# A change to a kernel

A Trainium2 kernel in raw Bass. Each change is traced through the code before it is run; then its result is given, and at the end why.

## The inputs

From the reference program:

~~~python
kernel_name = 'mk_prb_d1_jaxref_1024_081cb2'
def setup_inputs(seed: int = 0):
    np.random.seed(seed)
    _w = jnp.asarray
    def _L0_attn_setup():
        import jax, jax.numpy as jnp
        import numpy as np
        import math
        B, T, C = (2, 2048, 1024)
        H = 16
        D = C // H
        def alibi_slopes(n_heads):
            start = 2.0 ** (-2.0 ** (-(math.log2(n_heads) - 3)))
            return jnp.asarray([start * start ** i for i in range(n_heads)], dtype=jnp.float32)
        key = jax.random.key(seed)
        ks = jax.random.split(key, 6)
        x = jax.random.normal(ks[0], (B, T, C), dtype=jnp.float32)
        W_attn = jax.random.normal(ks[1], (C, 3 * C), dtype=jnp.float32) * 0.02
        b_attn = jnp.zeros((3 * C,), dtype=jnp.float32)
        W_proj = jax.random.normal(ks[2], (C, C), dtype=jnp.float32) * 0.02
        b_proj = jnp.zeros((C,), dtype=jnp.float32)
        temperature = jnp.ones((1,), dtype=jnp.float32) * 2.0
        return {'x': x, 'W_attn': W_attn, 'b_attn': b_attn, 'W_proj': W_proj, 'b_proj': b_proj, 'temperature': temperature}
    _L0_attn_in = _L0_attn_setup()
    def _L0_ffn_setup():
        import jax, jax.numpy as jnp
        import numpy as np
        DIM = 1024
        HIDDEN = 3072
        SCALE = 1.0 / 127.0
        def _dequant(w_int, dtype):
            return w_int.astype(dtype) * jnp.asarray(SCALE, dtype)
        key = jax.random.key(seed)
        k_x, k_g, k_u, k_d = jax.random.split(key, 4)
        x = jax.random.normal(k_x, (4, 2048, DIM), dtype=jnp.float32)
        w_gate = jax.random.randint(k_g, (HIDDEN, DIM), -127, 128, dtype=jnp.int32)
        w_up = jax.random.randint(k_u, (HIDDEN, DIM), -127, 128, dtype=jnp.int32)
        w_down = jax.random.randint(k_d, (DIM, HIDDEN), -127, 128, dtype=jnp.int32)
        return {'x': x, 'w_gate': w_gate, 'w_up': w_up, 'w_down': w_down}
    _L0_ffn_in = _L0_ffn_setup()
    _d = {
        "L0_attn_x": _L0_attn_in["x"],
        "L0_attn_W_attn": _L0_attn_in["W_attn"],
        "L0_attn_b_attn": _L0_attn_in["b_attn"],
        "L0_attn_W_proj": _L0_attn_in["W_proj"],
        "L0_attn_b_proj": _L0_attn_in["b_proj"],
        "L0_attn_temperature": _L0_attn_in["temperature"],
        "L0_ffn_w_gate": _L0_ffn_in["w_gate"],
        "L0_ffn_w_up": _L0_ffn_in["w_up"],
        "L0_ffn_w_down": _L0_ffn_in["w_down"],
    }
    _x0 = _d["L0_attn_x"]
    _d["L0_attn_x"] = jax.random.normal(jax.random.fold_in(jax.random.key(seed), 1), (8, 2048, 1024), dtype=_x0.dtype)
    del _x0
    return _d
~~~

## The kernel

This version passes the check below. Parts that the changes do not touch are left out, as marked.

~~~python
import contextlib
import math
import numpy as np
import ml_dtypes
import concourse.bass as bass
import concourse.mybir as mybir
from concourse.bass_utils import run_bass_kernel_spmd
from concourse.alu_op_type import AluOpType
F32 = mybir.dt.float32
BF16 = mybir.dt.bfloat16
I32 = mybir.dt.int32
AF = mybir.ActivationFunctionType
AX = mybir.AxisListType
BF = ml_dtypes.bfloat16
C = 1024
H = 16
HID = 3072
DC = C // 128
HCN = HID // 128
HCP = HCN // 2
NHP = H // 2
KS = 67
KT = 98
VW = 65
NPT = 8
# ... lines 26 to 39 stand in the diff
    for n in range(4 * H):
        b = n % 4
        for i in range(4):
            for c in range(b):
# ... lines 44 to 56 left out
def attention_plan(sg, tg):
# ... lines 58 to 70 left out
    while n_yt < 4 * NHP:
        k = len(steps)
        S, T, A, M = [], None, [], None
# ... lines 74 to 81 left out
        if t < len(tg) and m_at.get(tg[t][0], k) + 2 <= k:
            T = t
# ... lines 84 to 104 left out
        if qk_half:
            M = ("qk", qk, 1)
            qk, qk_half = qk + 1, 0
            misc_free = k + 2
        elif k >= misc_free:
            if todo_m and (scum >= m_from[todo_m[0]][0] or s == len(sg)) and k >= m_from[todo_m[0]][1]:
                n = todo_m.pop(0)
                m_at[n] = k
                M = ("m", n, 0)
                misc_free = k + 2
            elif qk < 8 * (NHP - 1) and scum >= 68 * (qk // 8) + 24 + 5 * (qk % 8):
                M = ("qk", qk, 0)
                qk_half = 1
            elif todo_y and k >= y_at[todo_y[0]]:
                n = todo_y.pop(0)
                M = ("yt", n, 0)
# ... lines 121 to 124 left out
def build_program(T):
    NT = T // 128
    NTB = T // 512
    nc = bass.Bass("TRN2", target_bir_lowering=False)
    def din(name, shape, dt):
# ... lines 130 to 138 stand in the diff
    wg_r = din("wg_r", [HCP, 128, 2048], I32)
    wu_r = din("wu_r", [HCP, 128, 2048], I32)
    wd_r = din("wd_r", [HCP, 128, 2048], I32)
    ident = din("ident", [128, 128], BF16)
# ... lines 143 to 149 stand in the diff
    st = contextlib.ExitStack()
    with st:
        E = st.enter_context
        sem = {s: E(nc.semaphore(s)) for s in SEMS}
        def sb(stack, name, shape, dt):
            return stack.enter_context(nc.sbuf_tensor(name, shape, dt))
# ... lines 156 to 164 stand in the diff
        eps_s = sb(st, "eps_s", [128, 1], F32)
        cvec_s = sb(st, "cvec_s", [128, 1], F32)
        cbq_s = sb(st, "cbq_s", [128, 8], F32)
        nm = [sb(st, f"nm{i}", [128, 4 * KT], BF16) for i in range(2)]
        with contextlib.ExitStack() as s6:
            hb1 = sb(s6, "hb1", [128, HCN * 512], BF16)
        xnT = sb(st, "xnT", [128, DC * T], BF16)
        wgbuf = [sb(st, f"wgbuf{i}", [128, 2048], BF16) for i in range(2)]
        wubuf = [sb(st, f"wubuf{i}", [128, 2048], BF16) for i in range(2)]
        wpj_b = sb(st, "wpj_b", [128, DC * C], BF16)
        with contextlib.ExitStack() as s0:
            xstage = [sb(s0, f"xstage{i}", [128, C], F32) for i in range(4)]
            wv_b = sb(s0, "wv_b", [128, DC * C], BF16)
        YT = sb(st, "YT", [128, NHP * T], BF16)
        with contextlib.ExitStack() as s1:
            Vt = sb(s1, "Vt", [128, NT * H * VW], BF16)
            with contextlib.ExitStack() as s2:
                xn_st = [sb(s2, f"xn_st{i}", [128, C], BF16) for i in range(4)]
                st6 = [sb(s2, f"st6_{i}", [128, 12], F32) for i in range(4)]
# ... lines 184 to 191 stand in the diff
            th_s = [sb(s1, f"th_s{i}", [128, 512], F32) for i in range(2)]
            gh_s = [sb(s1, f"gh_s{i}", [128, 512], BF16) for i in range(2)]
            hst = [sb(s1, f"hst{i}", [128, 512], BF16) for i in range(4)]
            cm = sb(s1, "cm", [128, 32], F32)
# ... lines 196 to 201 left out
            for p in range(2):
                qx.append([sb(s1, f"qx{p}{j}", [128, T], BF16) for j in range(2)])
                kx.append([sb(s1, f"kx{p}{j}", [128, T], BF16) for j in range(2)])
        with contextlib.ExitStack() as s3:
# ... lines 206 to 212 stand in the diff
            ps_t = s4.enter_context(nc.psum_tensor("ps_t", [128, 1024], F32))
            ps_y = s4.enter_context(nc.psum_tensor("ps_y", [128, 512], F32))
            ps_m = s4.enter_context(nc.psum_tensor("ps_m", [128, 512], F32))
            ps_gu = s4.enter_context(nc.psum_tensor("ps_gu", [128, 1024], F32))
        with contextlib.ExitStack() as s5:
            ps_dn = s5.enter_context(nc.psum_tensor("ps_dn", [128, 2048], F32))
        block = E(nc.Block())
        sg = score_groups()
        tg = key_groups()
        steps = attention_plan(sg, tg)
        NU = 4 * H
        S0 = [sum(1 for g in sg if g[0] < n) for n in range(NU + 1)]
# ... lines 225 to 230 stand in the diff
                         and x[3][1] % 8 == 7 and x[3][2]]
        xT3 = xnT.rearrange("p (d t) -> p d t", d=DC)
        m_users = [("a_k", 4)]
        def m_free(n):
# ... lines 235 to 257 left out
        def _(e):
            def shift(p, tc, k_not_q):
                par = p % 2
                if k_not_q:
                    e.wait_ge(sem["a_k"], 4 * p + tc + 1)
                else:
                    e.wait_ge(sem["v_q"], 4 * p + tc + 1)
                for j in range(2):
                    e.dma_start(out=(kx if k_not_q else qx)[par][j][0:64, tc * 512:(tc + 1) * 512],
                                in_=(kst if k_not_q else qst)[64 * j:64 * j + 64, tc * 512:(tc + 1) * 512]
                                ).then_inc(sem[f"l_h{par}{tc}"], 16)
            def pair_slopes(p):
                for j in range(2):
# ... lines 271 to 286 stand in the diff
                shift(0, tc, True)
            for k, (_, t, _, M) in enumerate(steps):
                if M is not None and M[0] == "qk" and M[2]:
                    p, u = M[1] // 8 + 1, M[1] % 8
                    if u == 0:
                        if p >= 2:
                            e.wait_ge(sem["p_t"], pair_done(p - 2))
# ... lines 294 to 297 left out
                if t == pair_done(NHP - 2):
                    e.wait_ge(sem["p_t"], pair_done(NHP - 2))
                    e.wait_ge(sem["p_qk"], 8 * NHP)
                    for tc in range(NTB):
                        e.wait_ge(sem[f"l_h1{tc}"], (96 if tc == 0 else 64) * (NHP // 2))
                    e.wait_ge(sem["s_wd"], 16 * HCP)
                    for j in range(8):
                        e.dma_start(out=wdres[:, j * 2048:(j + 1) * 2048], in_=wd_sc[j, :, :]).then_inc(
                            sem["l_wd"], 16)
            e.wait_ge(sem["p_t"], len(tg))
            for j in range(8, HCP):
                e.dma_start(out=wdres[:, j * 2048:(j + 1) * 2048], in_=wd_sc[j, :, :]).then_inc(
# ... lines 310 to 320 stand in the diff
                e.dma_start(out=hb[tb % 2][:, :], in_=h_sc[tb, :, :]).then_inc(sem[f"l_hb{tb % 2}"], 16)
        @block.gpsimd
        def _(e):
            def cast_qk(p):
                e.dma_start(out=wqk_b[p % 2][:, :], in_=wqk_r[p, :, :]).then_inc(sem[f"l_wq{p % 2}"], 16)
# ... lines 326 to 342 stand in the diff
                    e.memset(kx[q][j][64:96, :], 0.0).then_inc(sem["g_set"], 1)
                    e.wait_ge(sem["g_set"], k + 2)
                    e.memset(kx[q][j][96:98, :], 1.0).then_inc(sem["g_set"], 1)
            e.wait_ge(sem["v_xn"], NT - 4)
# ... lines 347 to 349 left out
            e.dma_start(out=wpj_b[:, :], in_=wproj_r[:, :]).then_inc(sem["l_wp"], 16)
            def silu(f):
                e.wait_ge(sem["a_th"], f + 1)
                e.tensor_scalar(th_s[f % 2][:, :], th_s[f % 2][:, :], 1.0, 1.0, AluOpType.add,
                                AluOpType.mult).then_inc(sem["g_th"], 1)
                e.wait_ge(sem["g_th"], f + 1)
                e.wait_ge(sem["a_g"], f + 1)
                if f >= 2:
                    e.wait_ge(sem["v_h"], f - 1)
                e.tensor_tensor(gs_s[f % 2][:, :], th_s[f % 2][:, :], gh_s[f % 2][:, :],
                                AluOpType.mult).then_inc(sem["g_s"], 1)
            for f in range(NF):
                silu(f)
                if f % 8 == 0 and f:
                    k = f // 8 - 1
                    if k + 2 < HCP:
                        e.wait_ge(sem["p_u"], 8 * (k + 1))
                        cast_gu(k + 2)
                for p in range(2, NHP):
                    if f == qk_free[p - 2]:
                        e.wait_ge(sem["p_qk"], 8 * (p - 1))
# ... lines 371 to 375 left out
                            e.dma_start(out=wd_sc[2 * k + j, :, :], in_=wd_r[2 * k + j, :, :]).then_inc(
                                sem["s_wd"], 16)
            e.wait_ge(sem["p_av"], len(tg))
            for tt in range(2):
# ... lines 380 to 393 stand in the diff
                e.wait_ge(sem["p_qk"], 8 * p + 2 * tc + 1)
                if p:
                    e.wait_ge(sem[f"l_h{(p - 1) % 2}{tc}"], (96 if tc == 0 else 64) * ((p - 1) // 2 + 1))
                e.tensor_scalar(qst[:, tc * 512:(tc + 1) * 512], ps_m[:, :], cvec_s[:, :],
                                cbq_s[:, p:p + 1], AluOpType.mult, AluOpType.add).then_inc(sem["v_q"], 1)
# ... lines 399 to 415 stand in the diff
                    e.wait_ge(sem[f"l_x{b}"], 16 * (i // 4 + 1))
                    for k in range(2):
                        e.bn_stats(st6[b][:, 6 * k:6 * k + 6], xstage[b][:, k * 512:(k + 1) * 512]).then_inc(
                            sem["v_ln"], 1)
                    e.wait_ge(sem["v_ln"], 4 * i + 1 if i else 2)
                    e.bn_aggr(mv[b][:, :], st6[b][:, :]).then_inc(sem["v_ln"], 1)
                if i:
                    b = (i - 1) % 4
                    e.wait_ge(sem["a_sd"], i)
                    e.reciprocal(rs[b][:, :], sd[b][:, :]).then_inc(sem["v_ln"], 1)
                    e.wait_ge(sem["v_ln"], 4 * i + (3 if i < NT else 0))
                    if i > 4:
# ... lines 428 to 447 stand in the diff
            evac_q(0, NTB - 1)
            y_due = []
            n_qk = 4
            for k, (S, _, A, M) in enumerate(steps):
                for n in y_due:
# ... lines 453 to 455 left out
                    e.wait_ge(sem["p_av"], T0[n + 1])
                    e.reciprocal(rc[:, par * 4:par * 4 + 4].unsqueeze(2), y3[:, :, 64:65]).then_inc(
                        sem["v_rc"], 1)
                    e.wait_ge(sem["v_rc"], n + 1)
                    if p and j == 0:
                        e.wait_ge(sem["p_yt"], 4 * (p - 1) + b + 1)
# ... lines 462 to 465 left out
                        AluOpType.mult, AluOpType.mult).then_inc(sem["v_y"], 1)
                y_due = [tg[a][0] for a in A if T0[tg[a][0] + 1] == a + 1]
                for s in S:
# ... lines 469 to 471 left out
                    e.wait_ge(sem["p_s"], s + 1)
                    e.tensor_reduce(cm[:, c0:c0 + 1], ps_s[:, s % 2 * 512:s % 2 * 512 + w], AX.X,
                                    AluOpType.max, negate=True).then_inc(sem["v_mx"], 1)
                    if S0[n + 1] == s + 1:
# ... lines 476 to 479 left out
                        e.wait_ge(sem["v_mx"], s + 1)
                        if n == 0:
                            e.wait_ge(sem["v_t"], 1)
                        if b:
                            e.tensor_reduce(f3, c3[:, :, 0:b + 1], AX.X, AluOpType.min).then_inc(
                                sem["v_mc"], 1)
                            src = f3
                            c += 1
                            e.wait_ge(sem["v_mc"], c)
                        else:
                            src = c3[:, :, 0:1]
                        if n >= 2:
                            e.wait_ge(sem["p_m"], n - 1)
                        e.tensor_copy(n3[:, :, 96:97], src).then_inc(sem["v_mc"], 1)
                        e.wait_ge(sem["v_mc"], c + 1)
                        e.tensor_tensor(n3[:, :, 97:98], src, n3[:, :, 96:97], AluOpType.subtract).then_inc(
                            sem["v_mc"], 1)
                if M is not None and M[0] == "qk" and M[2] and M[1] % 2 == 0:
                    evac_q(M[1] // 8 + 1, M[1] % 8 // 2)
                for f in units_ended(k, 15):
                    gate_times_up(f)
# ... lines 501 to 511 stand in the diff
                                           xres[tt % 2][:, half * 512:(half + 1) * 512],
                                           AluOpType.mult, AluOpType.add).then_inc(sem["v_out"], 1)
        @block.scalar
        def _(e):
            def evac_k(p, tc):
                e.wait_ge(sem["p_qk"], 8 * p + 2 * tc + 2)
                if p:
                    e.wait_ge(sem[f"l_h{(p - 1) % 2}{tc}"], (96 if tc == 0 else 64) * ((p - 1) // 2 + 1))
                e.activation(kst[:, tc * 512:(tc + 1) * 512], (ps_m if p else ps_y)[:, :], AF.Identity,
                             bias=bqk_s[:, 8 + p:9 + p]).then_inc(sem["a_k"], 1)
            def tanh_gate(f):
                e.wait_ge(sem["p_g"], f + 1)
                if f >= 2:
                    e.wait_ge(sem["g_s"], f - 1)
                e.activation(th_s[f % 2][:, :], ps_gu[:, 0:512], AF.Tanh, scale=0.5 / 127.0).then_inc(
# ... lines 527 to 545 stand in the diff
                    k = i - 2
                    e.wait_ge(sem["p_xT"], k + 1)
# ... lines 548 to 564 stand in the diff
            for k, (_, t, _, M) in enumerate(steps):
                if t is not None:
                    n, pieces = tg[t]
                    w = sum(x[3] for x in pieces)
                    e.wait_ge(sem["p_t"], t + 1)
                    if t >= NPT:
                        e.wait_ge(sem["p_av"], t - NPT + 1)
                    e.activation(pt[t % NPT][:, 0:w], ps_t[:, t % 2 * 512:t % 2 * 512 + w], AF.Exp).then_inc(
                        sem["a_e"], 1)
# ... lines 574 to 577 left out
                if M[0] == "m":
                    n = M[1]
                    h, b = n // 4, n % 4
                    e.wait_ge(sem["p_m"], n + 1)
                    e.activation(qx[h // 2 % 2][h % 2][96:98, b * 512:(b + 1) * 512], ps_m[96:98, :],
                                 AF.Copy).then_inc(sem["a_m"], 1)
                elif M[0] == "yt":
# ... lines 585 to 587 left out
                    e.wait_ge(sem["p_yt"], n_yt)
                    e.activation(YT[:, p * T + b * 512:p * T + (b + 1) * 512], ps_m[:, :], AF.Copy).then_inc(
                        sem["a_yt"], 1)
                elif M[2] and M[1] % 2:
# ... lines 592 to 597 stand in the diff
                f0 = (u % 2) * 128
                tc = u // 2
                for dc in dcs:
                    mm = e.matmul(ps[:, :], wqk_b[p % 2][:, f0 + dc * 256:f0 + dc * 256 + 128],
                                  xnT[:, dc * T + tc * 512:dc * T + (tc + 1) * 512],
                                  start=(dc == 0), stop=(dc == DC - 1))
                return mm
# ... lines 605 to 611 stand in the diff
                        e.wait_ge(sem["a_g"], f)
# ... lines 613 to 619 stand in the diff
                    if r == 7:
# ... lines 621 to 629 stand in the diff
                    if i >= 2:
                        e.wait_ge(sem["a_xe"], i - 1)
                    for dc in range(DC):
                        mm = e.matmul((ps_gu if i % 2 else ps_s)[:, dc * 128:dc * 128 + 128],
# ... lines 634 to 671 stand in the diff
                mid = m0 + (FM[k] - m0 + 1) // 2
                if t is not None:
                    n, pieces = tg[t]
                    h, b = n // 4, n % 4
                    q_, k_ = qx[h // 2 % 2][h % 2], kx[h // 2 % 2][h % 2]
                    c0 = t % 2 * 512
                    if t >= 2:
                        e.wait_ge(sem["a_e"], t - 1)
                    if T0[n] == t:
                        e.wait_ge(sem["a_m"], n + 1)
                    for x, (kt, i0, off, w) in enumerate(pieces):
                        last = x == len(pieces) - 1
                        diag = kt >= 4 * b
                        mm = e.matmul(ps_t[:, c0 + off:c0 + off + w], k_[0:KT, kt * 128:(kt + 1) * 128],
                                      q_[0:KT, b * 512 + i0 * 128:(b + 1) * 512],
                                      start=(x == 0), stop=(last and not diag))
                        if diag:
                            mm = e.matmul(ps_t[:, c0 + off:c0 + off + 128], ident_s[:, :], mask_s[:, 128:256],
                                          start=False, stop=last)
                    mm.then_inc(sem["p_t"], 1)
                gate_up(m0, mid)
                for s in S:
# ... lines 694 to 697 left out
                    r0 = s % 2 * 512
                    if s >= 2:
                        e.wait_ge(sem["v_mx"], s - 1)
# ... lines 701 to 703 left out
                    mm = e.matmul(ps_s[:, r0:r0 + w], q_[0:KS, b * 512 + i * 128:b * 512 + (i + 1) * 128],
                                  k_[0:KS, c0:c0 + w], start=True, stop=not diag)
                    if diag:
                        mm = e.matmul(ps_s[:, r0 + w - 128:r0 + w], ident_s[:, :], mask_s[:, 0:128],
                                      start=False, stop=True)
                    mm.then_inc(sem["p_s"], 1)
                gate_up(mid, FM[k])
                for a in A:
                    n, pieces = tg[a]
                    h = n // 4
                    e.wait_ge(sem["a_e"], a + 1)
                    if T0[n] == a and n:
                        e.wait_ge(sem["v_y"], n)
                    for x, (kt, i0, off, w) in enumerate(pieces):
                        for i in range(i0, 4):
                            c0 = off + (i - i0) * 128
                            mm = e.matmul(ps_y[:, i * VW:(i + 1) * VW], pt[a % NPT][:, c0:c0 + 128],
# ... lines 721 to 723 left out
                    mm.then_inc(sem["p_av"], 1)
# ... lines 725 to 728 left out
                if M[0] == "m":
                    n = M[1]
                    e.wait_ge(sem["v_mc"], MC0[n + 1])
                    for i in range(4):
                        mm = e.matmul(ps_m[0:KT, i * 128:(i + 1) * 128], nm[n % 2][:, i * KT:(i + 1) * KT],
                                      ident_s[:, :], start=(i == 0), stop=(i == 3))
                    mm.then_inc(sem["p_m"], 1)
                    n_m += 1
                elif M[0] == "yt":
                    n = M[1]
                    e.wait_ge(sem["v_y"], n + 1)
                    for i in range(4):
                        mm = e.matmul(ps_m[:, i * 128:(i + 1) * 128], ysb[n % 4][:, i * 128:(i + 1) * 128],
                                      ident_s[:, :], start=(i == 0), stop=(i == 3))
                    mm.then_inc(sem["p_yt"], 1)
                    n_m += 1
                elif M[2] == 0:
                    if M[1] % 8 == 0:
                        p = M[1] // 8 + 1
                        e.wait_ge(sem[f"l_wq{p % 2}"], 16 * (p // 2 + 1))
                    q_or_k(M[1] // 8 + 1, M[1] % 8, ps_m, range(0, 4))
                else:
# ... lines 751 to 785 stand in the diff
    start = 2.0 ** (-(2.0 ** -(math.log2(H) - 3)))
    slopes = np.array([start * start ** i for i in range(H)], dtype=np.float32)
    rest = slopes.astype(np.float64)[:, None] * np.arange(T, dtype=np.float64)[None, :]
    parts = []
    for _ in range(3):
        parts.append(rest.astype(np.float32).astype(BF))
        rest = rest - parts[-1].astype(np.float64)
    i = np.arange(128)
    masks = np.zeros((128, 256), dtype=np.float32)
    masks[:, 0:128][i[None, :] > i[:, None]] = -1e38
    masks[:, 128:256][i[:, None] > i[None, :]] = -1e38
    return {
        "ident": np.eye(128, dtype=BF),
# ... lines 799 to 805 stand in the diff
    wgr = np.ascontiguousarray(
        wg.reshape(HCP, 2, 128, DC, 128).transpose(0, 4, 1, 3, 2).reshape(HCP, 128, 2048))
    wur = np.ascontiguousarray(
        wu.reshape(HCP, 2, 128, DC, 128).transpose(0, 4, 1, 3, 2).reshape(HCP, 128, 2048))
    wdr = np.ascontiguousarray(
        wd.T.reshape(HCP, 2, 128, C).transpose(0, 2, 1, 3).reshape(HCP, 128, 2048))
    wqk = W_attn[:, :2 * C].reshape(DC, 128, 2, NHP, 128).transpose(3, 1, 0, 2, 4).reshape(NHP, 128, 2048)
# ... lines 813 to 821 stand in the diff
        "wg_r": wgr,
        "wu_r": wur,
        "wd_r": wdr,
# ... lines 825 to 827 left out
def kernel(L0_attn_x, L0_attn_W_attn, L0_attn_b_attn, L0_attn_W_proj,
           L0_attn_b_proj, L0_attn_temperature, L0_ffn_w_gate, L0_ffn_w_up,
           L0_ffn_w_down):
    T = int(L0_attn_x.shape[1])
    x = np.ascontiguousarray(np.asarray(L0_attn_x, dtype=np.float32))
    W_attn = np.asarray(L0_attn_W_attn, dtype=np.float32)
    b_attn = np.asarray(L0_attn_b_attn, dtype=np.float32)
# ... lines 835 to 845 left out
~~~

## The check

Each version is built for the chip and then run in the instruction-level simulator with its race detector on. The run must end, and the outputs must be finite and agree with the reference within bounds. A version can fail by a data race, a semaphore race, a deadlock, NaN or inf, wrong values, a read of memory that it has not written, or a refusal by the build. The simulator fills memory that was never written with NaN and refuses most reads of bytes that still belong to an earlier tile.

## Change 1, to the kernel above

~~~diff
--- before.py
+++ after.py
@@ -26,14 +26,14 @@
 LEAD = 22.0
 NF_ATT = 88
 SEMS = (
-    "l_const", "l_x0", "l_x1", "l_x2", "l_x3", "l_bv", "l_wv", "l_wq0", "l_wq1",
+    "l_id", "l_const", "l_x0", "l_x1", "l_x2", "l_x3", "l_bv", "l_wv0", "l_wv1", "l_bp", "l_wq0", "l_wq1",
     "l_h00", "l_h01", "l_h02", "l_h03", "l_h10", "l_h11", "l_h12", "l_h13",
     "l_gu0", "l_gu1", "s_wd", "l_wd", "l_wp", "s_h0", "s_h1", "s_h2", "s_h3",
     "l_hb0", "l_hb1", "l_xr0", "l_xr1", "s_out0", "s_out1",
-    "g_set", "g_th", "g_s",
-    "v_t", "v_bp", "v_cbq", "v_ln", "v_xn", "v_q", "v_mx", "v_mc", "v_rc", "v_y", "v_h", "v_out",
-    "a_c", "a_sd", "a_xe", "a_v", "a_k", "a_m", "a_e", "a_yt", "a_th", "a_g",
-    "p_c", "p_xT", "p_v", "p_qk", "p_s", "p_m", "p_t", "p_av", "p_yt", "p_g", "p_u", "p_d",
+    "g_set", "g_th", "g_s", "g_xr",
+    "v_t", "v_cbq", "v_ln", "v_xn", "v_q", "v_mx", "v_mc", "v_rc", "v_y", "v_h", "v_out",
+    "a_c", "a_sd", "a_xe", "a_v", "a_k", "a_m", "a_e", "a_yt", "a_th", "a_g", "a_b",
+    "p_c", "p_xT", "p_v", "p_qk", "p_s", "p_m", "p_t", "p_av", "p_yt", "p_g", "p_u", "p_b", "p_d", "p_dl",
 )
 def score_groups():
     out = []
@@ -130,9 +130,9 @@
         return nc.dram_tensor(name, shape, dt, kind="ExternalInput").ap()
     xin = din("xin", [T, C], F32)
     wqk_r = din("wqk_r", [NHP, 128, 2048], F32)
-    wv_r = din("wv_r", [128, DC * C], F32)
+    wv_r = din("wv_r", [2, 128, DC * 512], F32)
     battn_qk = din("battn_qk", [128, 16], F32)
-    battn_v = din("battn_v", [1, C], F32)
+    battn_v = din("battn_v", [128, DC], F32)
     wproj_r = din("wproj_r", [128, DC * C], F32)
     bproj = din("bproj", [1, C], F32)
     temp = din("temp", [1, 1], F32)
@@ -143,7 +143,6 @@
     masks = din("masks", [128, 256], BF16)
     slopes = din("slopes", [H, 3, T], BF16)
     ones_f = din("ones_f", [1, 128], F32)
-    ones_b = din("ones_b", [33, 128], BF16)
     out_d = nc.dram_tensor("out", [T, C], F32, kind="ExternalOutput").ap()
     h_sc = nc.dram_tensor("h_sc", [NTB, 128, HCN * 512], BF16, kind="Internal").ap()
     wd_sc = nc.dram_tensor("wd_sc", [HCP, 128, 2048], BF16, kind="Internal").ap()
@@ -156,9 +155,8 @@
         ident_s = sb(st, "ident_s", [128, 128], BF16)
         mask_s = sb(st, "mask_s", [128, 256], BF16)
         onesf_s = sb(st, "onesf_s", [1, 128], F32)
-        onesb_s = sb(st, "onesb_s", [33, 128], BF16)
         bqk_s = sb(st, "bqk_s", [128, 16], F32)
-        bpj_b = sb(st, "bpj_b", [33, C], BF16)
+        bv_b = sb(st, "bv_b", [128, DC], BF16)
         temp_s = sb(st, "temp_s", [1, 1], F32)
         t8_s = sb(st, "t8_s", [1, 1], F32)
         c11_s = sb(st, "c11_s", [1, 1], F32)
@@ -184,8 +182,6 @@
                 mv = [sb(s2, f"mv{i}", [128, 2], F32) for i in range(4)]
                 sd = [sb(s2, f"sd{i}", [128, 1], F32) for i in range(4)]
                 rs = [sb(s2, f"rs{i}", [128, 1], F32) for i in range(4)]
-                bv_b = sb(s2, "bv_b", [1, C], BF16)
-                bpj_f = sb(s2, "bpj_f", [1, C], F32)
             pt = [sb(s1, f"pt{i}", [128, 512], BF16) for i in range(NPT)]
             ysb = [sb(s1, f"ysb{i}", [128, 512], BF16) for i in range(4)]
             gs_s = [sb(s1, f"gs_s{i}", [128, 512], BF16) for i in range(2)]
@@ -206,7 +202,9 @@
             hb0 = sb(s3, "hb0", [128, HCN * 512], BF16)
             xres = [sb(s3, f"xres{i}", [128, C], F32) for i in range(2)]
             outsb = [sb(s3, f"outsb{i}", [128, C], F32) for i in range(2)]
-            pad = sb(s3, "pad", [128, (33280 + 24 * 1024 + 192 - 40 * 1024) // 4], F32)
+            bpj_f = sb(s3, "bpj_f", [1, C], F32)
+            bias_b = sb(s3, "bias_b", [128, C], F32)
+            pad = sb(s3, "pad", [128, (33280 + 24 * 1024 + 192 - 48 * 1024) // 4], F32)
             wdres = sb(s3, "wdres", [128, HCP * 2048], BF16)
         with contextlib.ExitStack() as s4:
             ps_s = s4.enter_context(nc.psum_tensor("ps_s", [128, 1024], F32))
@@ -225,6 +223,13 @@
         T0 = [sum(1 for g in tg if g[0] < n) for n in range(NU + 1)]
         MC0 = [sum(3 if m % 4 else 2 for m in range(n)) for n in range(NU + 1)]
         NF = NTB * HCN
+        def gu_of(f):
+            return (f // 4, f % 4) if f < NF_ATT else (f // 8 * 2 + f % 2, f % 8 // 2)
+        v_at = {i: [(i - 1, 0)] for i in range(1, 5)}
+        v_at[4] += [(tt, 1) for tt in range(4)]
+        for i in range(5, NT + 1):
+            v_at[i] = [(i - 1, 0), (i - 1, 1)]
+        V0 = {i: sum(len(v_at[k]) for k in v_at if k < i) for i in range(NT + 3)}
         FM = [NF_ATT * 16 * (k + 1) // len(steps) for k in range(len(steps))]
         hb = [hb0, hb1]
         qk_free = [4] + [FM[k] // 16 + 1 for k, x in enumerate(steps) if x[3] is not None and x[3][0] == "qk"
@@ -271,16 +276,16 @@
                     e.dma_start(out=kx[p % 2][j][64:67, :], in_=slopes[2 * p + j, :, :]).then_inc(
                         sem[f"l_h{p % 2}0"], 16)
             def store_h(f):
-                tb, hc = f % 4, f // 4
+                hc, tb = gu_of(f)
                 e.wait_ge(sem["v_h"], f + 1)
-                e.dma_start(out=h_sc[tb, :, hc * 512:(hc + 1) * 512], in_=hst[tb][:, :]).then_inc(
+                e.dma_start(out=h_sc[tb, :, hc * 512:(hc + 1) * 512], in_=hst[f % 4][:, :]).then_inc(
                     sem[f"s_h{tb}"], 16)
             for i in range(NT):
                 if i >= 4:
                     e.wait_ge(sem["v_xn"], i - 3)
                 e.dma_start(out=xstage[i % 4][:, :], in_=xin[i * 128:(i + 1) * 128, :]).then_inc(
                     sem[f"l_x{i % 4}"], 16)
-            e.wait_ge(sem["g_set"], 14)
+            e.wait_ge(sem["g_set"], 13)
             pair_slopes(0)
             for tc in range(NTB):
                 shift(0, tc, False)
@@ -310,11 +315,15 @@
                     sem["l_wd"], 16)
             for f in range(NF_ATT, NF):
                 store_h(f)
-            for tb in range(NTB):
+                if f == NF_ATT + 1:
+                    e.wait_ge(sem["s_h0"], 16 * HCN)
+                    e.wait_ge(sem["p_av"], len(tg))
+                    e.wait_ge(sem["p_yt"], 4 * NHP)
+                    e.dma_start(out=hb0[:, :], in_=h_sc[0, :, :]).then_inc(sem["l_hb0"], 16)
+                    e.dma_start(out=bpj_f[:, :], in_=bproj[:, :]).then_inc(sem["l_bp"], 16)
+            for tb in range(1, NTB):
                 e.wait_ge(sem[f"s_h{tb}"], 16 * HCN)
-                if tb == 0:
-                    e.wait_ge(sem["p_av"], len(tg))
-                elif tb == 1:
+                if tb == 1:
                     e.wait_ge(sem["p_u"], NF)
                 else:
                     e.wait_ge(sem["p_d"], 4 * (tb - 1))
@@ -326,17 +335,18 @@
             def cast_gu(j):
                 e.dma_start(out=wgbuf[j % 2][:, :], in_=wg_r[j, :, :]).then_inc(sem[f"l_gu{j % 2}"], 16)
                 e.dma_start(out=wubuf[j % 2][:, :], in_=wu_r[j, :, :]).then_inc(sem[f"l_gu{j % 2}"], 16)
-            e.dma_start(out=bv_b[0:1, :], in_=battn_v[:, :]).then_inc(sem["l_bv"], 16)
-            for d in range(4):
-                e.dma_start(out=wv_b[:, d * 2048:(d + 1) * 2048],
-                            in_=wv_r[:, d * 2048:(d + 1) * 2048]).then_inc(sem["l_wv"], 16)
-            cast_qk(0)
+            e.dma_start(out=bv_b[:, :], in_=battn_v[:, :]).then_inc(sem["l_bv"], 16)
             e.memset(Vt.rearrange("p (g d) -> p g d", d=VW)[:, :, 64:65], 1.0).then_inc(sem["g_set"], 1)
-            e.wait_ge(sem["g_set"], 1)
-            e.memset(bpj_b[:, :], 0.0).then_inc(sem["g_set"], 1)
+            e.wait_ge(sem["l_x0"], 16)
+            e.wait_ge(sem["l_x1"], 16)
+            for half in range(2):
+                e.dma_start(out=wv_b[:, half * 4096:(half + 1) * 4096], in_=wv_r[half, :, :]).then_inc(
+                    sem[f"l_wv{half}"], 16)
+                if half == 0:
+                    cast_qk(0)
             for q in range(2):
                 for j in range(2):
-                    k = 2 + 3 * (2 * q + j)
+                    k = 1 + 3 * (2 * q + j)
                     e.wait_ge(sem["g_set"], k)
                     e.memset(qx[q][j][64:96, :], 1.0).then_inc(sem["g_set"], 1)
                     e.wait_ge(sem["g_set"], k + 1)
@@ -380,14 +390,15 @@
                 e.dma_start(out=xres[tt][:, :], in_=xin[tt * 128:(tt + 1) * 128, :]).then_inc(
                     sem[f"l_xr{tt}"], 16)
             for tt in range(NT):
-                e.wait_ge(sem["v_out"], 2 * tt + 2)
-                e.dma_start(out=out_d[tt * 128:(tt + 1) * 128, :], in_=outsb[tt % 2][:, :]).then_inc(
-                    sem[f"s_out{tt % 2}"], 16)
-                if tt + 2 < NT:
-                    e.dma_start(out=xres[tt % 2][:, :], in_=xin[(tt + 2) * 128:(tt + 3) * 128, :]).then_inc(
+                if tt >= 2:
+                    e.wait_ge(sem["v_out"], 2 * (tt - 1))
+                    e.dma_start(out=xres[tt % 2][:, :], in_=xin[tt * 128:(tt + 1) * 128, :]).then_inc(
                         sem[f"l_xr{tt % 2}"], 16)
-            e.wait_ge(sem["s_out0"], 16 * NT // 2)
-            e.wait_ge(sem["s_out1"], 16 * NT // 2)
+                if tt == 0:
+                    e.wait_ge(sem["a_b"], 2)
+                e.wait_ge(sem[f"l_xr{tt % 2}"], 16 * (tt // 2 + 1))
+                e.tensor_tensor(xres[tt % 2][:, :], xres[tt % 2][:, :], bias_b[:, :], AluOpType.add).then_inc(
+                    sem["g_xr"], 1)
         @block.vector
         def _(e):
             def evac_q(p, tc):
@@ -399,17 +410,15 @@
             def gate_times_up(f):
                 e.wait_ge(sem["g_s"], f + 1)
                 e.wait_ge(sem["p_u"], f + 1)
-                if f >= 4:
+                if f >= NF_ATT + 4:
+                    e.wait_ge(sem[f"s_h{gu_of(f - 4)[1]}"], 16 * HCN)
+                elif f >= 4:
                     e.wait_ge(sem[f"s_h{f % 4}"], 16 * (f // 4))
                 e.scalar_tensor_tensor(hst[f % 4][:, :], ps_gu[:, 512:1024], 1.0 / 127.0, gs_s[f % 2][:, :],
                                        AluOpType.mult, AluOpType.mult).then_inc(sem["v_h"], 1)
             e.memset(eps_s[:, :], 1e-5)
             e.memset(nm[0][:, :], 0.0)
             e.memset(nm[1][:, :], 0.0).then_inc(sem["v_t"], 1)
-            e.wait_ge(sem["l_const"], 16 * 7)
-            e.tensor_scalar(t8_s[0:1, :], temp_s[0:1, :], 8.0, None, AluOpType.mult).then_inc(sem["v_t"], 1)
-            e.wait_ge(sem["v_t"], 2)
-            e.reciprocal(c11_s[0:1, :], t8_s[0:1, :]).then_inc(sem["v_t"], 1)
             for i in range(NT + 1):
                 if i < NT:
                     b = i % 4
@@ -428,20 +437,16 @@
                         e.wait_ge(sem["p_xT"], i - 4)
                     e.tensor_scalar(xn_st[b][:, :], xstage[b][:, :], mv[b][:, 0:1], rs[b][:, :],
                                     AluOpType.subtract, AluOpType.mult).then_inc(sem["v_xn"], 1)
-                if i == 2:
+                if i == 1:
+                    e.wait_ge(sem["l_const"], 16 * 4)
+                    e.tensor_scalar(t8_s[0:1, :], temp_s[0:1, :], 8.0, None, AluOpType.mult).then_inc(
+                        sem["v_t"], 1)
+                    e.wait_ge(sem["v_t"], 2)
+                    e.reciprocal(c11_s[0:1, :], t8_s[0:1, :]).then_inc(sem["v_t"], 1)
+                if i == 5:
                     e.wait_ge(sem["a_c"], 1)
                     e.tensor_scalar(cbq_s[:, :], bqk_s[:, 0:8], cvec_s[:, :], None, AluOpType.mult).then_inc(
                         sem["v_cbq"], 1)
-                    e.wait_ge(sem["g_set"], 2)
-                    e.tensor_scalar(bpj_f[0:1, :], bpj_f[0:1, :], 127.0, None, AluOpType.mult).then_inc(
-                        sem["v_bp"], 1)
-                    e.wait_ge(sem["v_bp"], 1)
-                    e.tensor_copy(bpj_b[0:1, :], bpj_f[0:1, :]).then_inc(sem["v_bp"], 1)
-                    e.wait_ge(sem["v_bp"], 2)
-                    e.tensor_tensor(bpj_f[0:1, :], bpj_f[0:1, :], bpj_b[0:1, :], AluOpType.subtract).then_inc(
-                        sem["v_bp"], 1)
-                    e.wait_ge(sem["v_bp"], 3)
-                    e.tensor_copy(bpj_b[32:33, :], bpj_f[0:1, :]).then_inc(sem["v_bp"], 1)
                     e.wait_ge(sem["v_cbq"], 1)
                 if i >= 6 and i % 4 == 2:
                     evac_q(0, i // 4 - 1)
@@ -501,11 +506,14 @@
             for f in range(NF_ATT, NF):
                 gate_times_up(f)
             for tt in range(NT):
-                e.wait_ge(sem["p_d"], tt + 1)
-                e.wait_ge(sem[f"l_xr{tt % 2}"], 16 * (tt // 2 + 1))
+                e.wait_ge(sem["g_xr"], tt + 1)
                 if tt >= 2:
                     e.wait_ge(sem[f"s_out{tt % 2}"], 16 * (tt // 2))
                 for half in range(2):
+                    if tt == NT - 1 and half == 0:
+                        e.wait_ge(sem["p_dl"], 1)
+                    else:
+                        e.wait_ge(sem["p_d"], tt + 1)
                     bk = (tt % 2) * 2 + half
                     e.scalar_tensor_tensor(outsb[tt % 2][:, half * 512:(half + 1) * 512],
                                            ps_dn[:, bk * 512:(bk + 1) * 512], 1.0 / 127.0,
@@ -527,19 +535,18 @@
                     sem["a_th"], 1)
                 e.activation(gh_s[f % 2][:, :], ps_gu[:, 0:512], AF.Copy, scale=0.5 / 127.0).then_inc(
                     sem["a_g"], 1)
-            for dst, src in ((ident_s[:, :], ident[:, :]), (mask_s[:, :], masks[:, :]),
-                             (onesf_s[:, :], ones_f[:, :]), (onesb_s[:, :], ones_b[:, :]),
-                             (bqk_s[:, :], battn_qk[:, :]), (temp_s[:, :], temp[:, :]),
-                             (bpj_f[:, :], bproj[:, :])):
+            e.dma_start(out=ident_s[:, :], in_=ident[:, :]).then_inc(sem["l_id"], 16)
+            for dst, src in ((onesf_s[:, :], ones_f[:, :]), (temp_s[:, :], temp[:, :]),
+                             (bqk_s[:, :], battn_qk[:, :]), (mask_s[:, :], masks[:, :])):
                 e.dma_start(out=dst, in_=src).then_inc(sem["l_const"], 16)
-            e.wait_ge(sem["l_const"], 16 * 7)
+            e.wait_ge(sem["v_t"], 1)
             V3 = Vt.rearrange("p (g d) -> p g d", d=VW)
             for i in range(NT + 3):
                 if i < NT:
                     b = i % 4
                     e.wait_ge(sem["v_ln"], 4 * i + 2 if i else 3)
                     e.activation(sd[b][:, :], mv[b][:, 1:2], AF.Sqrt, bias=eps_s[:, :]).then_inc(sem["a_sd"], 1)
-                if i == 0:
+                if i == 4:
                     e.wait_ge(sem["p_c"], 1)
                     e.activation(cvec_s[:, :], ps_m[:, 0:1], AF.Copy).then_inc(sem["a_c"], 1)
                 if 2 <= i < NT + 2:
@@ -548,17 +555,17 @@
                     e.activation(xT3[:, :, k * 128:(k + 1) * 128],
                                  (ps_gu if k % 2 else ps_s).rearrange("p (d t) -> p d t", d=DC),
                                  AF.Copy).then_inc(sem["a_xe"], 1)
-                if i >= 3:
-                    tt = i - 3
-                    for half in range(2):
-                        n = 2 * tt + half
-                        e.wait_ge(sem["p_v"], n + 1)
-                        if n == 0:
-                            e.wait_ge(sem["g_set"], 1)
-                        e.activation(V3[:, tt * H + half * 8:tt * H + half * 8 + 8, 0:64],
-                                     ps_t[:, n % 2 * 512:n % 2 * 512 + 512].rearrange("p (g d) -> p g d", d=64),
-                                     AF.Copy).then_inc(sem["a_v"], 1)
-                if i >= 7 and i % 4 == 3:
+                for x, (tt, half) in enumerate(v_at.get(i - 2, [])):
+                    n = V0[i - 2] + x
+                    e.wait_ge(sem["p_v"], n + 1)
+                    if n == 0:
+                        e.wait_ge(sem["g_set"], 1)
+                    e.activation(V3[:, tt * H + half * 8:tt * H + half * 8 + 8, 0:64],
+                                 ps_t[:, n % 2 * 512:n % 2 * 512 + 512].rearrange("p (g d) -> p g d", d=64),
+                                 AF.Copy).then_inc(sem["a_v"], 1)
+                    if i == 6 and x == 0:
+                        evac_k(0, 0)
+                if i >= 11 and i % 4 == 3:
                     evac_k(0, i // 4 - 1)
             evac_k(0, NTB - 1)
             n_yt = 0
@@ -592,6 +599,24 @@
                     evac_k(M[1] // 8 + 1, M[1] % 8 // 2)
             for f in range(NF_ATT, NF):
                 tanh_gate(f)
+            e.wait_ge(sem["v_h"], NF)
+            for half in range(2):
+                e.wait_ge(sem["p_b"], half + 1)
+                e.activation(bias_b[:, half * 512:(half + 1) * 512], (ps_m if half else ps_y)[:, :],
+                             AF.Copy).then_inc(sem["a_b"], 1)
+            for tt in range(NT):
+                if tt < NT - 1:
+                    e.wait_ge(sem["v_out"], 2 * tt + 2)
+                    e.dma_start(out=out_d[tt * 128:(tt + 1) * 128, :], in_=outsb[tt % 2][:, :]).then_inc(
+                        sem[f"s_out{tt % 2}"], 16)
+                    continue
+                for half in range(2):
+                    e.wait_ge(sem["v_out"], 2 * tt + half + 1)
+                    e.dma_start(out=out_d[tt * 128:(tt + 1) * 128, half * 512:(half + 1) * 512],
+                                in_=outsb[tt % 2][:, half * 512:(half + 1) * 512]).then_inc(
+                                    sem[f"s_out{tt % 2}"], 16)
+            e.wait_ge(sem["s_out0"], 16 * NT // 2)
+            e.wait_ge(sem["s_out1"], 16 * (NT // 2 + 1))
         @block.tensor
         def _(e):
             def q_or_k(p, u, ps, dcs):
@@ -605,7 +630,8 @@
             def gate_up(m0, m1):
                 for m in range(m0, m1):
                     f, r = divmod(m, 16)
-                    j, tb, dc = f // 8, f % 4, r % 8
+                    j, dc = f // 8, r % 8
+                    hc, tb = gu_of(f)
                     if r == 0 and f % 8 == 0:
                         e.wait_ge(sem[f"l_gu{j % 2}"], 32 * (j // 2 + 1))
                     if r == 0 and f:
@@ -613,7 +639,7 @@
                     if r == 8 and f:
                         e.wait_ge(sem["v_h"], f)
                     w = wubuf[j % 2] if r >= 8 else wgbuf[j % 2]
-                    w0 = f // 4 % 2 * 1024 + dc * 128
+                    w0 = hc % 2 * 1024 + dc * 128
                     mm = e.matmul(ps_gu[:, r // 8 * 512:r // 8 * 512 + 512], w[:, w0:w0 + 128],
                                   xnT[:, dc * T + tb * 512:dc * T + tb * 512 + 512],
                                   start=(dc == 0), stop=(dc == DC - 1))
@@ -621,9 +647,7 @@
                         mm.then_inc(sem["p_g"], 1)
                     if r == 15:
                         mm.then_inc(sem["p_u"], 1)
-            e.wait_ge(sem["l_const"], 16 * 7)
-            e.wait_ge(sem["v_t"], 3)
-            e.matmul(ps_m[:, 0:1], onesf_s[0:1, :], c11_s[0:1, :], start=True, stop=True).then_inc(sem["p_c"], 1)
+            e.wait_ge(sem["l_id"], 16)
             for i in range(NT + 2):
                 if i < NT:
                     e.wait_ge(sem["v_xn"], i + 1)
@@ -634,38 +658,41 @@
                                       xn_st[i % 4][:, dc * 128:(dc + 1) * 128], ident_s[:, :],
                                       start=(dc % 4 == 0), stop=(dc % 4 == 3))
                     mm.then_inc(sem["p_xT"], 1)
-                if 1 <= i <= NT:
-                    tt = i - 1
+                if i == 3:
+                    e.wait_ge(sem["v_t"], 3)
+                    e.wait_ge(sem["l_const"], 16 * 4)
+                    e.matmul(ps_m[:, 0:1], onesf_s[0:1, :], c11_s[0:1, :], start=True, stop=True).then_inc(
+                        sem["p_c"], 1)
+                for x, (tt, half) in enumerate(v_at.get(i, [])):
+                    n = V0[i] + x
                     e.wait_ge(sem["a_xe"], tt + 1)
                     if i == 1:
-                        e.wait_ge(sem["l_wv"], 64)
-                        e.wait_ge(sem["l_bv"], 16)
-                    for half in range(2):
-                        n = 2 * tt + half
-                        if n >= 2:
-                            e.wait_ge(sem["a_v"], n - 1)
-                        for dc in range(DC):
-                            e.matmul(ps_t[:, n % 2 * 512:n % 2 * 512 + 512],
-                                     xnT[:, dc * T + tt * 128:dc * T + (tt + 1) * 128],
-                                     wv_b[:, dc * C + half * 512:dc * C + half * 512 + 512],
-                                     start=(dc == 0), stop=False)
-                        e.matmul(ps_t[:, n % 2 * 512:n % 2 * 512 + 512], onesb_s[0:1, :],
-                                 bv_b[0:1, half * 512:half * 512 + 512], start=False, stop=True).then_inc(
-                                     sem["p_v"], 1)
-                if i >= 5 and i % 4 == 1:
-                    tc = i // 4 - 1
-                    if tc == 0:
+                        e.wait_ge(sem["l_wv0"], 16)
+                    if i == 4 and x == 1:
+                        e.wait_ge(sem["a_xe"], 4)
                         e.wait_ge(sem["l_wq0"], 16)
                         e.wait_ge(sem["a_c"], 1)
-                    else:
-                        e.wait_ge(sem["v_q"], tc)
-                        e.wait_ge(sem["a_k"], tc)
+                        q_or_k(0, 0, ps_m, range(DC)).then_inc(sem["p_qk"], 1)
+                        q_or_k(0, 1, ps_y, range(DC)).then_inc(sem["p_qk"], 1)
+                        e.wait_ge(sem["l_wv1"], 16)
+                    if n >= 2:
+                        e.wait_ge(sem["a_v"], n - 1)
+                    for dc in range(DC):
+                        mm = e.matmul(ps_t[:, n % 2 * 512:n % 2 * 512 + 512],
+                                      xnT[:, dc * T + tt * 128:dc * T + (tt + 1) * 128],
+                                      wv_b[:, half * 4096 + dc * 512:half * 4096 + dc * 512 + 512],
+                                      start=(dc == 0), stop=(dc == DC - 1))
+                    mm.then_inc(sem["p_v"], 1)
+                if i >= 9 and i % 4 == 1:
+                    tc = i // 4 - 1
+                    e.wait_ge(sem["v_q"], tc)
+                    e.wait_ge(sem["a_k"], tc)
                     q_or_k(0, 2 * tc, ps_m, range(DC)).then_inc(sem["p_qk"], 1)
                     q_or_k(0, 2 * tc + 1, ps_y, range(DC)).then_inc(sem["p_qk"], 1)
             e.wait_ge(sem["v_q"], NTB)
             e.wait_ge(sem["a_k"], NTB)
             e.wait_ge(sem["a_v"], 2 * NT)
-            e.wait_ge(sem["g_set"], 14)
+            e.wait_ge(sem["g_set"], 13)
             n_m = 0
             for k, (S, t, A, M) in enumerate(steps):
                 m0 = FM[k - 1] if k else 0
@@ -751,35 +778,52 @@
                     q_or_k(M[1] // 8 + 1, M[1] % 8, ps_m, range(4, 8)).then_inc(sem["p_qk"], 1)
                     n_m += 1
             gate_up(NF_ATT * 16, NF * 16)
+            e.wait_ge(sem["a_yt"], 4 * NHP)
+            e.wait_ge(sem["l_wp"], 16)
+            e.wait_ge(sem["l_bv"], 16)
+            e.wait_ge(sem["l_bp"], 16)
+            for half in range(2):
+                ps = ps_m if half else ps_y
+                for cc in range(DC):
+                    e.matmul(ps[:, :], bv_b[:, cc:cc + 1].broadcast_to([128, 128]),
+                             wpj_b[:, cc * C + half * 512:cc * C + half * 512 + 512], start=(cc == 0),
+                             stop=False)
+                e.matmul(ps[:, :], onesf_s[0:1, :], bpj_f[0:1, half * 512:half * 512 + 512], start=False,
+                         stop=True).then_inc(sem["p_b"], 1)
             e.wait_ge(sem["v_mx"], len(sg))
             e.wait_ge(sem["a_e"], len(tg))
-            e.wait_ge(sem["a_yt"], 4 * NHP)
-            e.wait_ge(sem["l_wp"], 16)
-            e.wait_ge(sem["v_bp"], 4)
+            def out_part(tt, kind, half, last):
+                tb, ts = divmod(tt, 4)
+                r0 = tt % 2 * 1024 + half * 512
+                if kind < DC:
+                    return e.matmul(ps_dn[:, r0:r0 + 512],
+                                    YT[:, kind * T + tt * 128:kind * T + (tt + 1) * 128],
+                                    wpj_b[:, kind * C + half * 512:kind * C + half * 512 + 512],
+                                    start=(kind == 0), stop=False)
+                hc = kind - DC
+                return e.matmul(ps_dn[:, r0:r0 + 512],
+                                hb[tb % 2][:, hc * 512 + ts * 128:hc * 512 + ts * 128 + 128],
+                                wdres[:, hc * 1024 + half * 512:hc * 1024 + half * 512 + 512],
+                                start=False, stop=last)
             for tt in range(NT):
                 tb, ts = divmod(tt, 4)
-                r0 = tt % 2 * 1024
                 if tt >= 2:
                     e.wait_ge(sem["v_out"], 2 * (tt - 1))
-                for cc in range(DC):
+                if tt == NT - 1:
+                    for kind in range(DC + HCN):
+                        mm = out_part(tt, kind, 0, kind == DC + HCN - 1)
+                    mm.then_inc(sem["p_dl"], 1)
+                    for kind in range(DC + HCN):
+                        mm = out_part(tt, kind, 1, kind == DC + HCN - 1)
+                    mm.then_inc(sem["p_d"], 1)
+                    continue
+                for kind in range(DC + HCN):
+                    if kind == DC and tt == 0:
+                        e.wait_ge(sem["l_wd"], 16 * HCP)
+                    if kind == DC and ts == 0:
+                        e.wait_ge(sem[f"l_hb{tb % 2}"], 16 * (tb // 2 + 1))
                     for half in range(2):
-                        e.matmul(ps_dn[:, r0 + half * 512:r0 + half * 512 + 512],
-                                 YT[:, cc * T + tt * 128:cc * T + (tt + 1) * 128],
-                                 wpj_b[:, cc * C + half * 512:cc * C + half * 512 + 512],
-                                 start=(cc == 0), stop=False)
-                for half in range(2):
-                    e.matmul(ps_dn[:, r0 + half * 512:r0 + half * 512 + 512], onesb_s[:, :],
-                             bpj_b[:, half * 512:half * 512 + 512], start=False, stop=False)
-                if tt == 0:
-                    e.wait_ge(sem["l_wd"], 16 * HCP)
-                if ts == 0:
-                    e.wait_ge(sem[f"l_hb{tb % 2}"], 16 * (tb // 2 + 1))
-                for hc in range(HCN):
-                    for half in range(2):
-                        mm = e.matmul(ps_dn[:, r0 + half * 512:r0 + half * 512 + 512],
-                                      hb[tb % 2][:, hc * 512 + ts * 128:hc * 512 + ts * 128 + 128],
-                                      wdres[:, hc * 1024 + half * 512:hc * 1024 + half * 512 + 512],
-                                      start=False, stop=(hc == HCN - 1))
+                        mm = out_part(tt, kind, half, kind == DC + HCN - 1)
                 mm.then_inc(sem["p_d"], 1)
     return nc
 def _consts(T):
@@ -799,7 +843,6 @@
         "masks": masks.astype(BF),
         "slopes": np.ascontiguousarray(np.stack(parts, axis=1)),
         "ones_f": np.ones((1, 128), dtype=np.float32),
-        "ones_b": np.ones((33, 128), dtype=BF),
     }
 def make_inputs(xb, W_attn, b_attn, W_proj, b_proj, temperature, wg, wu, wd, T):
     con = _consts(T)
@@ -813,9 +856,10 @@
     d = {
         "xin": np.ascontiguousarray(xb),
         "wqk_r": np.ascontiguousarray(wqk),
-        "wv_r": np.ascontiguousarray(W_attn[:, 2 * C:].reshape(DC, 128, C).transpose(1, 0, 2).reshape(128, DC * C)),
+        "wv_r": np.ascontiguousarray(
+            W_attn[:, 2 * C:].reshape(DC, 128, 2, 512).transpose(2, 1, 0, 3).reshape(2, 128, DC * 512)),
         "battn_qk": np.ascontiguousarray(b_attn[:2048].reshape(16, 128).T),
-        "battn_v": np.ascontiguousarray(b_attn[2048:].reshape(1, C)),
+        "battn_v": np.ascontiguousarray(b_attn[2048:].reshape(DC, 128).T),
         "wproj_r": np.ascontiguousarray(W_proj.reshape(DC, 128, C).transpose(1, 0, 2).reshape(128, DC * C)),
         "bproj": np.ascontiguousarray(b_proj.reshape(1, C)),
         "temp": np.ascontiguousarray(temperature.reshape(1, 1)),
~~~

### Trace

1. Hunks in order.
- SEMS: `l_wv` becomes `l_wv0/1`; `l_id`, `l_bp`, `g_xr`, `a_b`, `p_b`, `p_dl` are new; `v_bp` goes.
- Inputs: `wv_r` is split by half, `battn_v` becomes [128, 8], `ones_b` goes.
- SBUF: `bpj_b` and `onesb_s` go, `bv_b` moves to `st`; `bpj_f` and `bias_b` join s3, and `pad` shrinks.
- `gu_of` reorders gate units 88..95; `v_at`/`V0` reorder the V work.
- Sync: `store_h` indices, `g_set` 13, early `hb0` and `bpj_f` loads.
- GpSimd: load order, memset counts, residual plus bias add.
- Vector: `hst` wait, `t8`/`c11` at i=1, `cbq` at i=5, output waits.
- Scalar: constants, V evacuation, `bias_b`, output stores.
- Tensor: V order, first q/k moved, bias matmuls into `ps_y`/`ps_m`, last tile split.
- Host arrays follow.

2. Constants: NT=16, NTB=4, NF=96, HCN=24, HCP=12. `g_set` is 1 for Vt plus 4*3 = 13, and `k = 1 + 3 * (2 * q + j)` is 1, 4, 7, 10. The last memset brings 13, matching both waits. About 75 semaphores are named, below the 256 on the core, of which some are reserved.

3. s3 overlay, if s3 begins where s1 began. s3: `hb0` 0..24576, `xres` to 32768, `outsb` to 40960, `bpj_f` to 45056, `bias_b` to 49152, pad 58048-49152 = 8896, so `wdres` stays at 58048. s1: `Vt` 0..33280, `pt` to 41472, `ysb` to 45568, `gs_s` to 47616, `th_s` to 51712, `gh_s` to 53760, `hst` to 57856. Thus `bpj_f` lies on pt[7] and `ysb`; `bias_b` lies on the tail of ysb[3], on `gs_s` and on th_s[0].

4. Is `bpj_f` loaded over live data? Sync first waits `p_av` at len(tg) (all `pt` reads) and `p_yt` at 32 (all `ysb` reads by PE). The writers of those buffers precede these counts. The same `p_av` wait covers `hb0` over `Vt`. Closed.

5. Is `bias_b` written while the last gate units use `gs_s` and `th_s`? Scalar waits `v_h` at 96. Each `v_h` follows Vector's read of `gs_s` and its wait on `g_s`, and `g_s` follows GpSimd's reads of `th_s`. The `ysb` reads precede the bias matmuls that raise `p_b`. Closed. `outsb` covers `pt`; Vector waits `g_xr`, raised by GpSimd after its `p_av` wait.

6. Tail gate order. Units 88..95 give (22,0), (23,0), (22,1), (23,1), (22,2), (23,2), (22,3), (23,3). All have j=11, and `hc % 2` selects the weight half. Slot reuse: f=88..91 wait `s_h{f%4}` at 16*22, which is exactly the stores of hc 0..21, so 84..87 have left. f=92 and 93 wait `s_h0` at 384, which holds 22+2 stores including 88 and 89; f=94 and 95 do so for `s_h1`, with 90 and 91. Each wait is for the sum of all increments issued so far, so a partial completion cannot satisfy it.

7. Could sync's block at f=89 stall Vector? It needs stores 88 and 89, which are already issued, and attention counts that PE raises before the tail `gate_up`. Then 90.. are stored. No cycle. tb=1 still waits `p_u` at 96 before `hb1` covers `xnT`; the bias matmuls do not read `xnT`.

8. V order. `v_at[1..3]` hold one entry each, `v_at[4]` is (3,0),(0,1),(1,1),(2,1),(3,1), and 5..16 hold two: 3+5+24 = 32. V0[4]=3, V0[5]=8, V0[9]=16. Scalar visits `v_at[i-2]`, and i=18 reaches 16. The numbering agrees, with bank n%2 and `a_v` n-1 guarding it.

9. Deadlock in the prologue? Scalar i=4 waits `p_c`. PE at i=3 needs `v_xn` 4 (Vector i=4, needing `a_sd` 4 from Scalar i=3), `a_xe` 2 (Scalar i=3), `v_t` 3 and `l_const` 64. These all precede, so `p_c` comes. Vector i=5 waits `a_c` after issuing xn 4, so PE i=4 gets `v_xn` 5.

PE i=4: n=3 needs `a_xe` 4 (Scalar i=5) and `a_v` 2. Then come q and k, raising `p_qk` to 2; n=4 needs `a_v` 3 (Scalar i=5). n=5 needs `a_v` 4, given by Scalar i=6 at x=0. After that, Scalar's `evac_k(0, 0)` waits `p_qk` 2, already raised. Vector i=6 does its bn_aggr before `evac_q(0,0)`, so Scalar's `v_ln` 26 arrives. No cycle.

10. Later q/k: PE i=9, 13, 17 use tiles 4..7, 8..11, 12..15. At i=9 `a_xe` 9 has been waited; at i=17 the i=16 work waited `a_xe` 16. Scalar takes tc=1 at i=11, tc=2 at i=15 and tc=3 after the loop; Vector takes 10, 14 and after. Counts `v_q` and `a_k` tc guard `ps_m` and `ps_y`. Closed.

11. Removed constant waits. `ident_s` is covered by `l_id`. `mask_s` and `onesf_s` by PE's `l_const` 64 at i=3. `bqk_s` in `evac_k` is reached only after Scalar's `p_c` wait, which follows PE's `l_const` wait. Vector waits 64 itself before `temp_s` and `bqk_s`. `eps_s` is covered by `v_t` 1, on a later memset of Vector's strict FIFO queue, and again by `v_ln`.

12. Weight layout: `wv_r` is [half, p, dc, n], read at `half * 4096 + dc * 512`. `l_wv0` is waited at i=1 and `l_wv1` before n=4, the first half-1 read. `cast_qk(0)` between them raises `l_wq0`, which PE waits.

13. Bias algebra: normalized attention rows sum to 1, so adding b_v to V adds b_v @ W_proj to the projection. `bv_b[p, cc]` is b_v[128cc+p], matching `wpj_b` row p of chunk cc. The sum goes unscaled into the residual, while `ps_dn` is scaled by 1/127. The earlier bias was multiplied by 127 because it sat inside `ps_dn`, so that factor rightly disappears. The lines that put 127 into y are left out and unchanged.

14. Bias operands. The stationary operand is a bf16 column repeated with step 0; the Trainium skill's TensorE page gives Fast Weight Load a column-step range that includes 0. The closing matmul is fp32 by fp32, K=1, N=512, one bank. `start=(cc == 0)` opens each bank. `ps_y` is free: `a_yt` at 32 includes the last pair's transposes, which wait for `v_y`, so Vector's reads are over. `ps_m` is free by the same Scalar count and the in-order earlier users. `broadcast_to` is a builder method whose definition is not printed; this is a residual risk.

15. Are the bias and output banks disjoint? By the s4 order, `ps_dn` covers `ps_s` and `ps_t` (banks 0-3), with `ps_y` and `ps_m` after. Scalar's bias reads do not meet `out_part` writes. The waits on `v_mx` and `a_e` still stand before `ps_dn`.

16. Output loop. GpSimd tt=2 waits `v_out` 2 (both reads of xres[0]), loads, waits `l_xr0` 32, adds, raises `g_xr` 3; Vector waits it. tt=15: half 0 waits `p_dl` 1 on bank 2, half 1 waits `p_d` 16 (15 tiles plus one) on bank 3, so PE and Vector use different banks. Vector waits `s_out1` 112 = 7 stores. Scalar's final `s_out1` is 7*16+32 = 144 = 16*(8+1). tb=2 and 3 wait `p_d` 4 and 8, unaffected by `p_dl`.

17. Nothing found breaks order, count or layout. The riskiest new access is `bias_b` over `gs_s`/`th_s`, closed by Scalar's `e.wait_ge(sem["v_h"], NF)`. The forecast is a pass, with a small reserve for the builder and the step-0 operand.

Verdict before the run: it passes the check (chance of passing: 85 in 100).

### Result

The version passed the check. It also gave the right result on a Trainium2 chip.

## Why change 1 passed

A near version failed with a data race:

~~~text
RaceCondition: Single-core race (core 0)
WRITE(bias_b) without proper synchronization with prior op READ(gs_s1) which is DVE instruction #1158, but this WRITE is only synchronized with DVE instructions through #1157.
Prior Instruction I-3864 : DVE TensorScalarPtr out=[dt.bfloat16@hst3_set:[[512, 128], [1, 512]]] in=[dt.float32@ps_gu_set+512:[[1024, 128], [1, 512]], 0.007874015748031496, dt.bfloat16@gs_s1_set:[[512, 128], [1, 512]]] op0=AluOpType.mult reverse0=False op1=AluOpType.mult reverse1=False apply_transpose=False is_tensor_scalar_addr=False is_scalar_tensor_tensor=True is_tensor_tensor_scan=False negate_second_output=False  update:S[v_h]++1
[cut]
~~~

From that version to this one:

~~~diff
--- before.py
+++ after.py
@@ -319,4 +319,5 @@
                     e.wait_ge(sem["s_h0"], 16 * HCN)
                     e.wait_ge(sem["p_av"], len(tg))
+                    e.wait_ge(sem["p_yt"], 4 * NHP)
                     e.dma_start(out=hb0[:, :], in_=h_sc[0, :, :]).then_inc(sem["l_hb0"], 16)
                     e.dma_start(out=bpj_f[:, :], in_=bproj[:, :]).then_inc(sem["l_bp"], 16)
@@ -599,4 +600,5 @@
             for f in range(NF_ATT, NF):
                 tanh_gate(f)
+            e.wait_ge(sem["v_h"], NF)
             for half in range(2):
                 e.wait_ge(sem["p_b"], half + 1)
~~~

The tightest place is the s3 overlay. `bias_b` lies on the tail of `ysb[3]`, on both `gs_s` buffers and on `th_s[0]`. Without a further wait Scalar could fill it while Vector is still finishing the last gate unit, which reads `gs_s[1]` because unit 95 is odd.

PE's `p_b` does not cover that read: the bias matmuls follow `gate_up(NF_ATT * 16, NF * 16)` on PE but wait for no Vector work of unit 95. The line that covers it is `e.wait_ge(sem["v_h"], NF)`, placed before the first `e.activation(bias_b...` on Scalar. `v_h` reaches 96 only when the `scalar_tensor_tensor` of unit 95 has completed.

The near version lacked this wait. Its message names WRITE(bias_b) against READ(gs_s1) by DVE instruction #1158, the write being synchronized only through #1157. The prior instruction writes `hst3` and updates `v_h`, which fits unit 95 (95 % 4 = 3, 95 % 2 = 1).

The deciding rule is in the code and the message: when one engine writes over reused bytes that another engine read last, it needs a wait from which that reader's completion follows. The other added line, `e.wait_ge(sem["p_yt"], 4 * NHP)`, also orders the `bpj_f` load after the last `ysb` reads, as the wait on `v_h` in `store_h(89)` already does.

The trace in hindsight. Step 5 decided it: Scalar waits `v_h` at 96 before `bias_b`, the pair the near version's message names.

Step 3's "`bias_b` lies on the tail of ysb[3], on `gs_s` and on th_s[0]" agrees with the printed order and sizes: 45056 to 49152 covers ysb[3]'s last 512 bytes, `gs_s` and 1536 bytes of th_s[0], so it stands. 

Step 14 left `broadcast_to` and the step-0 stationary operand open; the build and the runs show that both are accepted, but `b_attn` and `b_proj` are zeros in the inputs, so the values that pass through them, and the bias algebra of step 13, are not tested. Step 3 rested on s3 starting where s1 does; the printed code opens s3 after s1 has closed, and the message confirms the `bias_b` over `gs_s1` overlap. Step 13 rested on left-out lines for y's factor of 127.

To carry over. When a new SBUF buffer is overlaid on buffers of an earlier phase, list every old buffer its bytes cover and find, on the writing engine, a wait that implies completion of each one's last reader; a semaphore from the later work of an engine other than the reader's does not imply it unless that engine had itself passed a wait that implies that reader's completion.
